# Pacing of the indirect DMAs that the GpSimd queue issues: chunk gathers, row gathers, first-edge scatters and the final node gathers

A Trainium2 kernel in raw Bass, reviewed for correctness before it was run.

## The reference

~~~python
import numpy as np
import jax
import jax.numpy as jnp
def _softmax(x, axis=-1):
    return jax.nn.softmax(x, axis=axis)
def _gelu(x):
    return jax.nn.gelu(x, approximate=True)
def _silu(x):
    return jax.nn.silu(x)
def _sigmoid(x):
    return jax.nn.sigmoid(x)
def _layernorm(x, axis=-1, eps=1e-05):
    m = jnp.mean(x, axis=axis, keepdims=True)
    v = jnp.var(x, axis=axis, keepdims=True)
    return (x - m) / jnp.sqrt(v + eps)
def _scatter_add(tgt, idx, src, axis=0):
    return tgt.at[idx].add(src)
def _segment_sum(src, seg, n):
    return jax.ops.segment_sum(src, seg, n)
kernel_name = 'mk_gnn_preln_d1_gnn_r32_a4e86e'
def setup_inputs(seed: int=0):
    np.random.seed(seed)
    _w = jnp.asarray
    def _rec_inputs():
        import jax
        import jax.numpy as jnp
        _gk = jax.random.key(seed)
        x = -0.0005121 + 1.001 * jax.random.normal(jax.random.fold_in(_gk, 1), (3125, 32), jnp.float32)
        _s = jax.random.randint(jax.random.fold_in(_gk, 2), (50000,), 0, 3125, jnp.int32)
        _d = jax.random.randint(jax.random.fold_in(_gk, 3), (50000,), 0, 3125, jnp.int32)
        _loop = jnp.arange(3125, dtype=jnp.int32)
        src = jnp.concatenate([_s, _d, _loop])
        dst = jnp.concatenate([_d, _s, _loop])
        _o = jnp.argsort(dst, stable=True)
        src = src[_o]
        dst = dst[_o]
        edge_attr_32 = -5.3897e-05 + 0.999841 * jax.random.normal(jax.random.fold_in(_gk, 12), (103125, 32), jnp.float32)
        return (x, src, dst, edge_attr_32)
    x, src, dst, edge_attr_32 = _rec_inputs()
    def _L0_gnn_setup():
        import jax, jax.numpy as jnp
        import numpy as np
        N = 3125
        E = 25000
        H = 4
        D = 32
        NL = 3
        DN = 32
        DE = 32
        def _egat_layer(nf, ef, src, dst, W_ni, W_nj, W_fij, W_node, attn, bias):
            f_ni = nf @ W_ni
            f_nj = nf @ W_nj
            f_fij = ef @ W_fij
            f_out = f_ni[src] + f_nj[dst] + f_fij + bias
            f_out = jax.nn.leaky_relu(f_out, 0.2).reshape(-1, H, D)
            e = jnp.einsum('ehd,hd->eh', f_out, attn)
            emax = jax.ops.segment_max(e, dst, num_segments=N)
            a = jnp.exp(e - emax[dst])
            denom = jax.ops.segment_sum(a, dst, num_segments=N)
            a = a / denom[dst]
            h = (nf @ W_node).reshape(-1, H, D)
            m = h[src] * a[:, :, None]
            h_out = jax.ops.segment_sum(m, dst, num_segments=N)
            return (h_out, f_out)
        key = jax.random.key(seed)
        ks = jax.random.split(key, 10)
        s = 1.0 / np.sqrt(DN)
        inp = {'nf': jax.random.normal(ks[0], (N, DN), jnp.float32), 'ef': jax.random.normal(ks[1], (E, DE), jnp.float32), 'src': jax.random.randint(ks[2], (E,), 0, N, jnp.int32), 'dst': jax.random.randint(ks[3], (E,), 0, N, jnp.int32), 'W_ni': jax.random.normal(ks[4], (NL, DN, H * D), jnp.float32) * s, 'W_nj': jax.random.normal(ks[5], (NL, DN, H * D), jnp.float32) * s, 'W_fij': jax.random.normal(ks[6], (NL, DE, H * D), jnp.float32) * s, 'W_node': jax.random.normal(ks[7], (NL, DN, H * D), jnp.float32) * s, 'attn': jax.random.normal(ks[8], (NL, H, D), jnp.float32) * s, 'bias': jnp.zeros((NL, H * D), jnp.float32)}
        return inp
    _L0_gnn_all = _L0_gnn_setup()
    _L0_gnn_in = {k: v for k, v in _L0_gnn_all.items() if k in ('W_ni', 'W_nj', 'W_fij', 'W_node', 'attn', 'bias')}
    del _L0_gnn_all
    return {'x': x, 'src': src, 'dst': dst, 'edge_attr_32': edge_attr_32, 'L0_gnn_W_ni': _L0_gnn_in['W_ni'], 'L0_gnn_W_nj': _L0_gnn_in['W_nj'], 'L0_gnn_W_fij': _L0_gnn_in['W_fij'], 'L0_gnn_W_node': _L0_gnn_in['W_node'], 'L0_gnn_attn': _L0_gnn_in['attn'], 'L0_gnn_bias': _L0_gnn_in['bias']}
def reference(x, src, dst, edge_attr_32, L0_gnn_W_ni, L0_gnn_W_nj, L0_gnn_W_fij, L0_gnn_W_node, L0_gnn_attn, L0_gnn_bias):
    import jax
    import jax.numpy as jnp
    def _L0_gnn_ref(nf, ef, src, dst, W_ni, W_nj, W_fij, W_node, attn, bias):
        import jax, jax.numpy as jnp
        import numpy as np
        N = 3125
        E = 25000
        H = 4
        D = 32
        NL = 3
        DN = 32
        DE = 32
        def _egat_layer(nf, ef, src, dst, W_ni, W_nj, W_fij, W_node, attn, bias):
            f_ni = nf @ W_ni
            f_nj = nf @ W_nj
            f_fij = ef @ W_fij
            f_out = f_ni[src] + f_nj[dst] + f_fij + bias
            f_out = jax.nn.leaky_relu(f_out, 0.2).reshape(-1, H, D)
            e = jnp.einsum('ehd,hd->eh', f_out, attn)
            emax = jax.ops.segment_max(e, dst, num_segments=N)
            a = jnp.exp(e - emax[dst])
            denom = jax.ops.segment_sum(a, dst, num_segments=N)
            a = a / denom[dst]
            h = (nf @ W_node).reshape(-1, H, D)
            m = h[src] * a[:, :, None]
            h_out = jax.ops.segment_sum(m, dst, num_segments=N)
            return (h_out, f_out)
        for l in range(NL):
            nfh, efh = _egat_layer(nf, ef, src, dst, W_ni[l], W_nj[l], W_fij[l], W_node[l], attn[l], bias[l])
            nf = nfh.mean(axis=1)
            ef = efh.mean(axis=1)
        return nf
    h = jnp.maximum(_layernorm(x, axis=-1), 0.0)
    x = x + _L0_gnn_ref(h, edge_attr_32, src, dst, L0_gnn_W_ni, L0_gnn_W_nj, L0_gnn_W_fij, L0_gnn_W_node, L0_gnn_attn, L0_gnn_bias)
    return x
_drawn_inputs = setup_inputs
def setup_inputs(seed=0):
    import zlib
    import numpy as np
    out = dict(_drawn_inputs(seed))
    spreads = {'L0_gnn_bias': (0.0, 0.8)}
    factors = {'edge_attr_32': 8.0,
     'L0_gnn_W_ni': 8.0,
     'L0_gnn_W_nj': 8.0,
     'L0_gnn_W_fij': 8.0,
     'L0_gnn_attn': 8.0}
    for name, (base, spread) in spreads.items():
        noise = np.random.default_rng([zlib.crc32(name.encode()), seed]).standard_normal(out[name].shape)
        drawn = base * np.exp(spread * noise) if base else spread * noise
        out[name] = jnp.asarray(drawn.astype(out[name].dtype))
    for name, factor in factors.items():
        out[name] = (out[name] * factor).astype(out[name].dtype)
    return out
~~~

## The kernel before

This version passed the check below.

Parts that the change does not touch are left out, as marked.

~~~python
from contextlib import ExitStack
import concourse.bass as bass
from concourse import mybir
F32 = mybir.dt.float32
I32 = mybir.dt.int32
ALU = mybir.AluOpType
ACT = mybir.ActivationFunctionType
AX = mybir.AxisListType
P = 128
GT = 4
SB = 16
SUBS = 3
SUP = SB * SUBS
RING = 3
BIG = 1e38
FAR = float(1 << 20)
SLOPE = 0.2
def egat_kernel(nc, x, src, dst, edge_attr, W_ni, W_nj, W_fij, W_node, attn, bias, out):
    N, D = x.shape
    E = src.shape[0]
    L, H, _ = attn.shape
    HD = H * D
    C = D + 1
    K = C + 2 * D
    DST0, EF0 = C, C + D
    NG = -(-E // (P * GT))
    T = NG * GT
    NS = -(-T // SUP)
    NB = -(-T // SB)
    GB = SB // GT
    GS = SUP // GT
    FULL = E // T
    REST = E - FULL * T
    NQ = 125
    NCOL = N // NQ
    M = H + D
    W1 = SB + 1
    CH = C * H
    UR = CH + H
    HALF = [(0, D // 2), (D // 2, C)]
    assert NQ * NCOL == N and HD == P and FULL < P and E < P * T and NB == NS * SUBS
    def sup_w(s):
        return min(SUP, T - s * SUP)
    def sub_w(b):
        return min(SB, T - b * SB)
    def groups_to(q):
        l, s = divmod(q, NS)
        return l * NG + min((s + 1) * GS, NG)
    def scores_to(k):
        l, b = divmod(k, NB)
        return l * NG + min((b + 1) * GB, NG)
    nf_tab = nc.dram_tensor("nf_tab", (N, D), F32, kind="Internal").ap()
    ef_tab = nc.dram_tensor("ef_tab", (P * T, D), F32, kind="Internal").ap()
    edge_first = nc.dram_tensor("edge_first", (P * T, D), F32, kind="Internal").ap()
    u_tab = nc.dram_tensor("u_tab", (P * T, UR), F32, kind="Internal").ap()
    dst_tab = nc.dram_tensor("dst_tab", (P, T), F32, kind="Internal").ap()
    run_tab = nc.dram_tensor("run_tab", (N + 1, 1), F32, kind="Internal").ap()
    FULL16 = FULL // 16 * 16
    whole = [slice(a, b) for a, b in ((0, FULL16), (FULL16, FULL)) if b > a]
    NW = len(whole)
    ef_blk = ef_tab.rearrange("(p t) d -> p (t d)", t=T)
    first_blk = edge_first.rearrange("(p t) d -> p (t d)", t=T)
    u_blk = u_tab.rearrange("(p t) c -> p (t c)", t=T)
    attr_blk = edge_attr[0:FULL * T, :].rearrange("(p t) d -> p t d", t=T)
    with ExitStack() as ctx:
        def sb(name, shape, dt=F32):
            return ctx.enter_context(nc.sbuf_tensor(name, shape, dt))
        def ps(name, shape):
            return ctx.enter_context(nc.psum_tensor(name, shape, F32))
        def sem(name):
            return ctx.enter_context(nc.semaphore(name))
        rows = [sb(f"rows{s}", [P, SUP * K]) for s in range(RING)]
        rows3 = [r[:, :].rearrange("p (t k) -> p t k", k=K) for r in rows]
        first_st = [sb(f"first_st{s}", [P, SUP * D]) for s in range(2)]
        first3 = [a[:, :].rearrange("p (t d) -> p t d", d=D) for a in first_st]
        ef_st = [sb(f"ef_st{s}", [P, SUP * D]) for s in range(2)]
        ef_st3 = [a[:, :].rearrange("p (t d) -> p t d", d=D) for a in ef_st]
        ef_new = sb("ef_new", [P, 2 * SUP * D])
        U = [sb(f"U{s}", [P, CH * W1]) for s in range(2)]
        mx = [sb(f"mx{s}", [P, H * W1]) for s in range(2)]
        mx3 = [a[:, :].rearrange("p (t h) -> p t h", h=H) for a in mx]
        up = [sb(f"up{s}", [P, SB * UR]) for s in range(2)]
        up3 = [a[:, :].rearrange("p (t c) -> p t c", c=UR) for a in up]
        sc = [sb(f"sc{s}", [P, H * SB]) for s in range(2)]
        sc3 = [a[:, :].rearrange("p (t h) -> p t h", h=H) for a in sc]
        e_dec = [sb(f"e_dec{s}", [P, H * W1]) for s in range(2)]
        ed3 = [a[:, :].rearrange("p (t h) -> p t h", h=H) for a in e_dec]
        e_wt = [sb(f"e_wt{s}", [P, H * SB]) for s in range(2)]
        xT = [sb(f"xT{s}", [P, GT * P]) for s in range(2)]
        f_low2 = sb("f_low", [P, 2 * GT * P])
        f_low = [f_low2[:, y * GT * P:(y + 1) * GT * P] for y in range(2)]
        lr2 = sb("lr", [P, 2 * GT * P])
        lr = [lr2[:, y * GT * P:(y + 1) * GT * P] for y in range(2)]
        src_sb = sb("src_sb", [P, T], I32)
        same = sb("same", [P, T])
        cut = sb("cut", [P, T])
        ident = sb("ident", [P, P])
        nf = sb("nf", [P, NCOL * D])
        nf3 = nf[0:NQ, :].rearrange("q (b d) -> q b d", d=D)
        x_sb = sb("x_sb", [NQ, NCOL * D])
        w_edge = [sb(f"w_edge{l}", [K, HD]) for l in range(L)]
        w_out = [sb(f"w_out{l}", [P, M]) for l in range(L)]
        w_node = [sb(f"w_node{l}", [P, D]) for l in range(L)]
        w_mean = sb("w_mean", [P, L * D])
        first_idx = sb("first_idx", [P, NCOL], I32)
# ... lines 106 to 126 left out
        s4 = s_nd[0:NQ, :].rearrange("q (b d h) -> q b d h", h=H, d=D)
        xT_ps2 = ps("xT_ps", [P, 2 * GT * P])
        xT_ps = [xT_ps2[:, y * GT * P:(y + 1) * GT * P] for y in range(2)]
        f_ps = [ps(f"f_ps{s}", [P, GT * P]) for s in range(2)]
        o_ps = ps("o_ps", [P, GT * P])
        wide_ps = ps("wide_ps", [P, 2 * GT * P])
        dbc = [wide_ps[:, y * GT * P:(y + 1) * GT * P] for y in range(2)]
        wts = dbc[0][:, (C - D // 2) * W1:(C - D // 2) * W1 + H * SB]
        n_ps = wide_ps[0:NQ, 0:NCOL * D]
        runs_ps = ps("runs_ps", [P, GT * P])
        same_b = [runs_ps[:, s * SUP:(s + 1) * SUP] for s in range(2)]
        cut_b = [runs_ps[:, (2 + s) * SUP:(3 + s) * SUP] for s in range(2)]
# ... lines 139 to 149 left out
        slots = [a[:, c * T:(c + 1) * T] for a, n in
                 ((rows[1], SUP * K // T), (rows[2], SUP * K // T), (ef_new, 2 * SUP * D // T),
                  (U[0], CH * W1 // T), (U[1], CH * W1 // T), (z, NCOL * UR // T),
                  (s_nd, NCOL * HD // T), (f_low2, 1), (lr2, 1)) for c in range(n)]
        assert len(slots) >= NCOL
        zeroed = sem("zeroed")
        made = sem("made")
# ... lines 157 to 165 left out
        chunk_idx = sem("chunk_idx")
        chunk_in = [sem(f"chunk_in{w}") for w in range(5)]
        counted = sem("counted")
        run_out = sem("run_out")
# ... lines 170 to 174 left out
        first_clear = sem("first_clear")
        first_out = sem("first_out")
        d1_in = sem("d1_in")
        src_rows = [[sem(f"src_rows{s}_{a}") for a in range(GS)] for s in range(RING)]
        ef_in = [sem(f"ef_in{s}") for s in range(2)]
        ef_clear = sem("ef_clear")
# ... lines 181 to 211 left out
        u_fixed = sem("u_fixed")
        z_in = [sem(f"z_in{a}") for a in range(3)]
        nd = sem("nd")
        s_turned = sem("s_turned")
        sT_ready = sem("sT_ready")
        n_ready = sem("n_ready")
        x_out = sem("x_out")
        groups = [range(g, min(g + GT, NCOL)) for g in range(0, NCOL, GT)]
        parts = [range(0, 2), range(2, 4), range(4, len(groups))]
        part_cols = [range(groups[p[0]][0], groups[p[-1]][-1] + 1) for p in parts]
        col_part = [a for a, cols in enumerate(part_cols) for _ in cols]
        NPART = len(parts)
        assert part_cols[2][0] * D == GT * P
        JS, NDS = 11, 3 * NPART
        WAVES = 5
        WCOLS = NCOL // WAVES
        DB = NQ
        DSTEP = -(-D // (GS - 3))
        WI = 16 * (5 + H)
        ENDJ = NG + 8
        REST_SUPS = -(-REST // SUP)
        def ef_loads(q):
            if q >= NS:
                return 1
            return NW + 1 if q < REST_SUPS else NW
        def ef_in_count(q):
            return 16 * sum(ef_loads(a) for a in range(q % 2, q + 1, 2))
        def visits(q, a):
            return sum((v % NS) * GS + a < NG for v in range(q % RING, q + 1, RING))
        def carry_of(u, w):
            return u[:, 0:CH * (w + 1)].rearrange("p (c t h) -> p c t h", t=w + 1, h=H)
        def ef_stores_to(q):
            return 16 * (q // 2 + 1)
        with nc.Block() as block:
            @block.sync
            def _(eng):
# ... lines 248 to 250 left out
                def load_first(q):
                    s = q % NS
                    if q >= 2:
                        eng.wait_ge(dst_spread, (q - 1) * D)
                    eng.wait_ge(first_out, (q // NS + 1) * 16 * NCOL)
                    eng.dma_start(first_st[q % 2][:, 0:sup_w(s) * D],
                                  first_blk[:, s * SUP * D:(s * SUP + sup_w(s)) * D]
                                  ).then_inc(first_in[q % 2], 16)
                def load_ef(q):
                    l, s = divmod(q, NS)
                    w, to = sup_w(s), ef_st3[q % 2]
                    if q >= 2:
# ... lines 263 to 274 left out
                    else:
                        eng.wait_ge(ef_out[(q - NS) % 2], ef_stores_to(q - NS))
                        eng.dma_start(ef_st[q % 2][:, 0:w * D],
                                      ef_blk[:, s * SUP * D:(s * SUP + w) * D]
                                      ).then_inc(ef_in[q % 2], 16)
                def store_ef(q):
                    s = q % NS
                    w = sup_w(s)
                    eng.wait_ge(ef_ready, groups_to(q))
                    eng.dma_start(ef_blk[:, s * SUP * D:(s * SUP + w) * D],
                                  ef_new[:, (q % 2) * SUP * D:(q % 2 * SUP + w) * D]
                                  ).then_inc(ef_out[q % 2], 16)
                def store_u(k):
                    b = k % NB
                    eng.wait_ge(up_ready, 2 * k + 2)
                    w = sub_w(b)
                    eng.dma_start(u_blk[:, b * SB * UR:(b * SB + w) * UR], up[k % 2][:, 0:w * UR]
                                  ).then_inc(u_out[k % 2], 16)
                eng.dma_start(x_sb[:, :],
                              x.rearrange("(q b) d -> q (b d)", b=NCOL)).then_inc(x_in, 16)
                dst2 = dst[0:FULL * T].rearrange("(p t) -> p t", t=T)
                src2 = src[0:FULL * T].rearrange("(p t) -> p t", t=T)
                eng.wait_ge(zeroed, 3)
                for a in whole:
                    eng.dma_start(dcol[a, 1:T + 1], dst2[a, :]).then_inc(dst_in, 16)
                eng.dma_start(dcol[FULL:FULL + 1, 1:REST + 1],
                              dst[FULL * T:E].rearrange("(p t) -> p t", p=1)).then_inc(dst_in, 16)
                for a in whole:
                    eng.dma_start(dcol[a.start + 1:a.stop + 1, 0:1], dst2[a, T - 1:T],
                                  allow_slow_non_contiguous=True).then_inc(dst_in, 16)
                for a in whole:
                    eng.dma_start(src_sb[a, :], src2[a, :]).then_inc(src_in, 16)
                eng.dma_start(src_sb[FULL:FULL + 1, 0:REST],
                              src[FULL * T:E].rearrange("(p t) -> p t", p=1)).then_inc(src_in, 16)
                eng.wait_ge(prep, 1)
                eng.dma_start(dst_tab[:, :], up[1][:, 1:T + 1]).then_inc(dst_out, 16)
                eng.wait_ge(nf_ready, NPART)
                store_nf()
                eng.wait_ge(w_made, 1)
                for l in range(L):
                    eng.dma_start(w_edge[l][0:D, :], W_ni[l, :, :]).then_inc(w_in, 16)
                    eng.dma_start(w_edge[l][D:C, :], bias[l:l + 1, :]).then_inc(w_in, 16)
                    eng.dma_start(w_edge[l][DST0:EF0, :], W_nj[l, :, :]).then_inc(w_in, 16)
                    eng.dma_start(w_edge[l][EF0:K, :], W_fij[l, :, :]).then_inc(w_in, 16)
                    for h in range(H):
                        eng.dma_start(w_out[l][h * D:(h + 1) * D, h:h + 1],
                                      attn[l, h:h + 1, :].rearrange("a d -> d a"),
                                      allow_slow_non_contiguous=True).then_inc(w_in, 16)
                    eng.dma_start(w_node[l][:, :],
                                  W_node[l, :, :].rearrange("c (h d) -> (c h) d", h=H)
                                  ).then_inc(w_in, 16)
                eng.wait_ge(ef_clear, 1)
                load_ef(0)
                load_ef(1)
                eng.wait_ge(prep, 13)
                eng.dma_start(run_tab[0:N, :].rearrange("(q b) o -> q (b o)", b=NCOL),
                              rden[0:NQ, 0:NCOL]).then_inc(run_out, 16)
                eng.dma_start(run_tab[N:N + 1, :], u_end[0:1, 0:1]).then_inc(run_out, 16)
                eng.wait_ge(run_out, 32)
                eng.dma_start(rden[0:NQ, NCOL:2 * NCOL],
                              run_tab[1:N + 1, :].rearrange("(q b) o -> q (b o)", b=NCOL)
                              ).then_inc(run_in, 16)
                for l in range(L):
                    q0, k0 = l * NS, l * NB
                    load_first(q0)
                    load_first(q0 + 1)
                    for s in range(NS):
                        if s and l < L - 1:
                            store_ef(q0 + s - 1)
                        if s + 2 < NS:
                            load_first(q0 + s + 2)
                            load_ef(q0 + s + 2)
                        for b in range(max(SUBS * s - 2, 0), SUBS * s + 1):
                            store_u(k0 + b)
                    if l < L - 1:
                        store_ef(q0 + NS - 1)
                    for b in range(SUBS * (NS - 1) + 1, NB):
                        store_u(k0 + b)
                    if l < L - 1:
                        load_ef(q0 + NS)
                        load_ef(q0 + NS + 1)
                        eng.wait_ge(nf_ready, (l + 2) * NPART)
                        store_nf()
                eng.wait_ge(nf_ready, (L + 1) * NPART + 1)
                eng.dma_start(out.rearrange("(q b) d -> q (b d)", b=NCOL), x_sb[:, :]
                              ).then_inc(x_out, 16)
                eng.wait_ge(x_out, 16)
            @block.gpsimd
            def _(eng):
                eng.iota(jw[:, 0:P].bitcast(I32), pattern=[[1, P]], base=0, channel_multiplier=-1
                         ).then_inc(made, 1)
                eng.iota(first_idx[:, :], pattern=[[1, NCOL]], base=0, channel_multiplier=NCOL
                         ).then_inc(made, 1)
                eng.iota(end_get[:, :], pattern=[[0, 1]], base=0, channel_multiplier=T
                         ).then_inc(made, 1)
                eng.wait_ge(dst_out, 16)
                eng.wait_ge(chunk_idx, 1)
                eng.wait_ge(normed, 9)
                for b in range(NCOL):
                    eng.indirect_dma_start(slots[b], None, dst_tab[:, :],
                                           bass.IndirectOffsetOnAxis(
                                               ap=last_idx[:, b:b + 1], axis=0)
                                           ).then_inc(chunk_in[b // WCOLS], 16)
                def gather_cols(l, cols):
                    for t in cols:
                        q, c = l * NS + t // SUP, t % SUP
                        if c == 0 and q >= RING:
                            eng.wait_ge(prod_done, (q - RING + 1) * SUBS)
                        if t == SUP and l == 0:
                            eng.wait_ge(counted, NCOL)
                        eng.indirect_dma_start(rows[q % RING][:, c * K:c * K + D], None,
                                               nf_tab[:, :],
                                               bass.IndirectOffsetOnAxis(
                                                   ap=src_sb[:, t:t + 1], axis=0)
                                               ).then_inc(src_rows[q % RING][c // GT], 16)
                def scatter_first(l):
                    for b in range(NCOL):
                        if b == part_cols[col_part[b]][0]:
                            eng.wait_ge(nf_ready, l * NPART + (col_part[b] + 1))
                        eng.indirect_dma_start(edge_first[:, :],
                                               bass.IndirectOffsetOnAxis(
                                                   ap=first_idx[:, b:b + 1], axis=0),
                                               nf[:, b * D:(b + 1) * D], None,
                                               bounds_check=P * T - 1, oob_is_err=False
                                               ).then_inc(first_out, 16)
                def gather_d1(l):
                    eng.wait_ge(tab_out, l * 16 + 16)
                    eng.indirect_dma_start(nf_d1[:, :], None, nf_tab[:, :],
                                           bass.IndirectOffsetOnAxis(ap=d1_idx[:, 0:1], axis=0)
                                           ).then_inc(d1_in, 16)
                eng.wait_ge(tab_out, 16)
                eng.wait_ge(src_in, 16 * (NW + 1))
                HEADC = 24
                gather_cols(0, range(HEADC))
                eng.wait_ge(run_out, 32)
                eng.wait_ge(prep, 14)
                eng.indirect_dma_start(m_in[:, 0:1], None, run_tab[:, :],
                                       bass.IndirectOffsetOnAxis(ap=d1_idx[:, 0:1], axis=0)
                                       ).then_inc(run_end_in, 16)
                eng.wait_ge(prep, 28)
                gather_d1(0)
                eng.wait_ge(first_clear, 16 * NS)
                scatter_first(0)
                gather_cols(0, range(HEADC, T))
                for l in range(L):
                    if l:
                        scatter_first(l)
                        gather_d1(l)
                        gather_cols(l, range(T))
                    kk = (l + 1) * NB
                    eng.wait_ge(u_out[0], 16 * ((kk + 1) // 2))
                    eng.wait_ge(u_out[1], 16 * (kk // 2))
                    eng.indirect_dma_start(u_end[:, :], None, u_tab[:, :],
                                           bass.IndirectOffsetOnAxis(ap=end_get[:, 0:1], axis=0)
                                           ).then_inc(end_in, 16)
                    eng.wait_ge(j, l * JS + JS)
                    eng.indirect_dma_start(u_tab[:, :],
                                           bass.IndirectOffsetOnAxis(ap=end_put[:, 0:1], axis=0),
                                           u_end[:, :], None,
                                           bounds_check=P * T - 1, oob_is_err=False
                                           ).then_inc(u_fixed, 16)
                    eng.wait_ge(u_fixed, l * 16 + 16)
                    for b in range(NCOL):
                        eng.indirect_dma_start(z[:, b * UR:(b + 1) * UR], None,
                                               u_tab[:, :],
                                               bass.IndirectOffsetOnAxis(
                                                   ap=last_idx[:, b:b + 1], axis=0)
                                               ).then_inc(z_in[col_part[b]], 16)
            @block.tensor
            def _(eng):
                eng.wait_ge(prep, 3)
                eng.transpose(f_ps[0][:, 0:P], jwT[:, 0:P], ident[:, :]).then_inc(lasts_t, 1)
                for l in range(L):
                    n0 = l * NG
                    def turn(g):
                        n, y = n0 + g, (n0 + g) % 2
                        q, a = l * NS + g // GS, g % GS
                        if a == 0:
                            eng.wait_ge(dst_spread, (q + 1) * D)
                            eng.wait_ge(ef_put, q + 1)
                        eng.wait_ge(src_rows[q % RING][a], visits(q, a) * 16 * GT)
                        if n >= 2:
                            eng.wait_ge(xT_ready, n - 1)
                        else:
                            eng.wait_ge(counted, NCOL)
                        for u in range(GT):
                            mm = eng.transpose(xT_ps[y][0:K, u * P:(u + 1) * P],
                                               rows3[q % RING][:, a * GT + u, :], ident[:, :])
                        mm.then_inc(turned, 1)
                    def edges(g):
                        n, y = n0 + g, (n0 + g) % 2
                        eng.wait_ge(xT_ready, n + 1)
                        if n >= 2:
                            eng.wait_ge(lr_ready, n - 1)
                        eng.matmul(f_ps[y][:, :], w_edge[l][:, :], xT[y][0:K, :],
                                   start=True, stop=True).then_inc(f_ready, 1)
                    def scores(g):
                        n, y = n0 + g, (n0 + g) % 2
                        eng.wait_ge(lr_ready, n + 1)
                        if n:
                            eng.wait_ge(sc_ready, n)
                            eng.wait_ge(ef_ready, min(n, (L - 1) * NG))
                        m = M if l < L - 1 else H
                        for u in range(GT):
                            mm = eng.matmul(o_ps[:, u * m:(u + 1) * m],
                                            lr[y][:, u * P:(u + 1) * P], w_out[l][:, 0:m],
                                            start=True, stop=True)
                        mm.then_inc(o_ready, 1)
                    eng.wait_ge(w_in, L * WI)
                    for g in range(-2, NG):
                        if g + 2 < NG:
                            turn(g + 2)
                        if 0 <= g + 1 < NG:
                            edges(g + 1)
                        if g >= 0:
                            scores(g)
                    eng.wait_ge(m_wide, (l + 1) * H)
                    for h in range(H):
                        mm = eng.transpose(f_ps[0][:, h * P:(h + 1) * P],
                                           m_spread[:, h * P:(h + 1) * P], ident[:, :])
                    mm.then_inc(m_turned, 1)
                    eng.wait_ge(j, l * JS + 4)
                    for h in range(H):
                        mm = eng.transpose(f_ps[1][:, h * P:(h + 1) * P],
                                           jw[:, h * P:(h + 1) * P], ident[:, :])
                    mm.then_inc(jw_turned, 1)
                    eng.wait_ge(j, l * JS + 5)
                    last = ((l + 1) * NB - 1) % 2
                    eng.wait_ge(up_ready, 2 * (l + 1) * NB)
                    for h in range(H):
                        mm = eng.matmul(o_ps[:, h * C:(h + 1) * C], jwT[:, h * P:(h + 1) * P],
                                        up3[last][:, sub_w(NB - 1) - 1, 0:CH]
                                        .rearrange("p (c h) -> p h c", h=H)[:, h, :],
                                        start=True, stop=True)
                    mm.then_inc(u_in_ready, 1)
                    def node_turn(n):
                        for a, p in enumerate(parts):
                            if n == p[0]:
                                eng.wait_ge(nd, l * NDS + 3 * (a + 1))
                        if n >= 2:
                            eng.wait_ge(sT_ready, l * len(groups) + (n - 1))
                        for u, b in enumerate(groups[n]):
                            mm = eng.transpose(xT_ps[n % 2][:, u * DB:(u + 1) * DB],
                                               s_nd[0:NQ, b * HD:(b + 1) * HD],
                                               ident[0:NQ, 0:NQ])
                        mm.then_inc(s_turned, 1)
                    for n in range(len(groups)):
                        if any(n == p[0] for p in parts):
                            node_turn(n)
                        if not any(n == p[-1] for p in parts):
                            node_turn(n + 1)
                        eng.wait_ge(sT_ready, l * len(groups) + (n + 1))
                        for u, b in enumerate(groups[n]):
                            mm = eng.matmul(n_ps[:, b * D:(b + 1) * D],
# ... lines 529 to 533 left out
            def _(eng):
                eng.wait_ge(normed, 6)
                eng.activation(var, var, ACT.Sqrt).then_inc(rooted, 1)
                eng.wait_ge(zeroed, 4)
                for s in range(NS):
                    eng.dma_start(first_blk[:, s * SUP * D:(s * SUP + sup_w(s)) * D],
                                  first_st[0][:, 0:sup_w(s) * D]
                                  ).then_inc(first_clear, 16)
                eng.wait_ge(counted, NCOL)
                for l in range(L):
                    n0 = l * NG
                    def put_ef(s):
                        q, w = l * NS + s, sup_w(s)
                        eng.wait_ge(ef_in[q % 2], ef_in_count(q))
                        if q >= RING:
                            eng.wait_ge(turned, groups_to(q - RING))
                        eng.activation(rows3[q % RING][:, 0:w, EF0:K], ef_st3[q % 2][:, 0:w, :],
                                       ACT.Copy).then_inc(ef_put, 1)
                    def take_xT(g):
# ... lines 553 to 565 left out
                    def take_scores(g):
                        n = n0 + g
                        k, i = l * NB + g // GB, g % GB
                        q, a = l * NS + g // GS, g % GS
                        m = M if l < L - 1 else H
                        if i == 0 and k >= 2:
                            eng.wait_ge(prod_done, k - 1)
                        eng.wait_ge(o_ready, n + 1)
                        o3 = o_ps[:, 0:GT * m].rearrange("p (t m) -> p t m", m=m)
                        eng.activation(sc3[k % 2][:, i * GT:(i + 1) * GT, :], o3[:, :, 0:H],
                                       ACT.Copy).then_inc(sc_ready, 1)
                        if l < L - 1:
                            if a == 0 and q >= 2:
                                eng.wait_ge(ef_out[q % 2], ef_stores_to(q - 2))
                            c = ((q % 2) * SUP + a * GT) * D
                            eng.activation(ef_new[:, c:c + GT * D]
                                           .rearrange("p (t d) -> p t d", d=D),
                                           o3[:, :, H:M], ACT.Copy).then_inc(ef_ready, 1)
# ... lines 584 to 611 left out
                    for g in range(-2, ENDJ):
                        k, i = l * NB + g // GB - 1, g % GB
                        mine = g >= GB and g // GB - 1 < NB
                        if mine and i == 3:
                            widen(k, 2)
                            widen(k, 3)
# ... lines 618 to 621 left out
                        if 0 <= g < NG:
                            take_scores(g)
                        if mine and i == 0:
                            weigh(k)
                            widen(k, 0)
                            widen(k, 1)
                        if g + 1 == NG - 1:
                            lower(g + 1)
                        if i == 1 and g >= 2 * GB and g // GB - 2 < NB:
                            lay_out(k - 1)
                        if g >= 0 and g % GS == 2 and g // GS + 1 < NS:
                            put_ef(g // GS + 1)
                    eng.wait_ge(j, l * JS + 3)
                    eng.activation(jw[:, :], jw[:, :], ACT.Exp).then_inc(j_exp1, 1)
                    eng.wait_ge(j, l * JS + 8)
                    eng.activation(j_wts[:, :, :], j_exp[:, :, :], ACT.Exp).then_inc(j_exp2, 1)
                    for n in range(len(groups)):
                        w = len(groups[n]) * DB
                        eng.wait_ge(s_turned, l * len(groups) + (n + 1))
                        if n >= 2:
                            eng.wait_ge(n_ready, l * len(groups) + (n - 1))
                        eng.activation(xT[n % 2][:, 0:w], xT_ps[n % 2][:, 0:w], ACT.Copy
                                       ).then_inc(sT_ready, 1)
            @block.vector
            def _(eng):
# ... lines 647 to 729 left out
                for b in range(NCOL):
                    if b % WCOLS == 0:
                        eng.wait_ge(chunk_in[b // WCOLS], 16 * WCOLS)
                    if b:
                        eng.wait_ge(counted, b)
# ... lines 735 to 782 left out
                for l in range(L):
                    n0, k0, q0 = l * NG, l * NB, l * NS
                    sums0 = k0
                    def slice_b(s):
# ... lines 787 to 794 left out
                    def spread_dst(s, ds):
                        q = q0 + s
                        if ds[0] == 0:
                            eng.wait_ge(first_in[q % 2], 16 * (q // 2 + 1))
                            if s == 0:
                                eng.wait_ge(d1_in, l * 16 + 16)
                            else:
                                eng.wait_ge(dst_spread, q * D)
                            if q >= RING:
                                eng.wait_ge(turned, groups_to(q - RING))
                        w = sup_w(s)
                        eng.wait_ge(sliced, 2 * q + 2)
                        for d in ds:
                            before = (nf_d1[:, d:d + 1] if s == 0 else
                                      rows3[(q - 1) % RING][:, SUP - 1, DST0 + d:DST0 + d + 1])
                            eng.tensor_tensor_scan(rows3[q % RING][:, 0:w, DST0 + d],
                                                   same_b[q % 2][:, 0:w],
                                                   first3[q % 2][:, 0:w, d], before,
# ... lines 813 to 850 left out
                    def product(b):
                        k, s, w = k0 + b, (k0 + b) % 2, sub_w(b)
                        i = b % SUBS
                        r = (q0 + b // SUBS) % RING
                        u4 = carry_of(U[s], w)
                        if k:
# ... lines 857 to 887 left out
                    for g in range(-1, ENDJ):
# ... lines 889 to 891 left out
                        if 0 <= b < NB:
                            if i == 0:
                                soften(b)
                            elif i == 1:
                                product(b)
                                if g == NG - 1:
                                    leaky(g)
                            elif i == 2:
                                add_up(b, 0)
                                add_up(b, 1)
                            else:
                                add_up(b, 2)
                                add_up(b, 3)
                        if 0 <= g < NG and g // GS + 1 < NS:
                            s, a = g // GS + 1, g % GS
                            if a == 0:
                                slice_b(s)
                            ds = range(a * DSTEP, min((a + 1) * DSTEP, D))
                            if len(ds):
                                spread_dst(s, ds)
                    last = ((l + 1) * NB - 1) % 2
# ... lines 913 to 957 left out
                    rden3 = rden[0:NQ, :].rearrange("q (b h) -> q b h", h=H)
                    for a, cols in enumerate(part_cols):
                        c, n = slice(cols[0], cols[-1] + 1), len(cols)
                        eng.wait_ge(z_in[a], (l + 1) * 16 * n)
                        eng.reciprocal(rden3[:, c, :], z3[:, c, HD:HD + H]).then_inc(nd, 1)
                        eng.wait_ge(nd, l * NDS + (3 * a + 1))
# ... lines 964 to 968 left out
                        eng.tensor_tensor(s4[:, c, :, :],
                                          z3[:, c, 0:HD].rearrange("q b (d h) -> q b d h", h=H),
                                          wide(rden3[:, c, :]
                                               .rearrange("q b (o h) -> q b o h", o=1),
                                               [NQ, n, D, H]), ALU.mult).then_inc(nd, 1)
                        eng.wait_ge(n_ready, l * len(groups) + (parts[a][-1] + 1))
                        eng.tensor_copy(nf3[:, c, :],
                                        n_ps[:, c.start * D:c.stop * D]
# ... lines 977 to 980 left out
_INS = ['x', 'src', 'dst', 'edge_attr_32', 'L0_gnn_W_ni', 'L0_gnn_W_nj', 'L0_gnn_W_fij',
        'L0_gnn_W_node', 'L0_gnn_attn', 'L0_gnn_bias']
def kernel(**inputs):
# ... lines 984 to 989 left out
    for name in _INS:
        a = _np.ascontiguousarray(inputs[name])
        arrays[f"in_{name}_dram"] = a
        args.append(nc.dram_tensor(f"in_{name}_dram", a.shape, _mybir.dt.from_np(a.dtype),
                                   kind="ExternalInput").ap())
    args.append(nc.dram_tensor("out_0_dram", inputs['x'].shape, _mybir.dt.float32,
# ... lines 996 to 1000 left out
~~~

## The change

The kernel issues long runs of indirect DMAs from GpSimd without waiting, so many descriptors can pile up on one queue. The change bounds that backlog. `pace` and the wait before the `z` gathers let about `QUEUED = 4` older transfers of a run stay outstanding, and `pace_group` holds each four-column row gather until the group two before it has landed. All new waits are on completion semaphores that already exist, so no data path, index or buffer changes.

~~~diff
--- before.py
+++ after.py
@@ -11,8 +11,9 @@
 SB = 16
 SUBS = 3
 SUP = SB * SUBS
 RING = 3
+QUEUED = 4
 BIG = 1e38
 FAR = float(1 << 20)
 SLOPE = 0.2
 def egat_kernel(nc, x, src, dst, edge_attr, W_ni, W_nj, W_fij, W_node, attn, bias, out):
@@ -366,12 +367,24 @@
                 eng.iota(first_idx[:, :], pattern=[[1, NCOL]], base=0, channel_multiplier=NCOL
                          ).then_inc(made, 1)
                 eng.iota(end_get[:, :], pattern=[[0, 1]], base=0, channel_multiplier=T
                          ).then_inc(made, 1)
+                def pace(landed, count):
+                    if count > QUEUED:
+                        eng.wait_ge(landed, 16 * (count - QUEUED))
+                def pace_group(l, g):
+                    if g >= 2:
+                        q, a = l * NS + (g - 2) // GS, (g - 2) % GS
+                        eng.wait_ge(src_rows[q % RING][a], visits(q, a) * 16 * GT)
+                    elif g == 1 and l:
+                        eng.wait_ge(d1_in, (l + 1) * 16)
+                    elif l:
+                        eng.wait_ge(first_out, (l + 1) * 16 * NCOL - 32)
                 eng.wait_ge(dst_out, 16)
                 eng.wait_ge(chunk_idx, 1)
                 eng.wait_ge(normed, 9)
                 for b in range(NCOL):
+                    pace(chunk_in[b // WCOLS], b % WCOLS)
                     eng.indirect_dma_start(slots[b], None, dst_tab[:, :],
                                            bass.IndirectOffsetOnAxis(
                                                ap=last_idx[:, b:b + 1], axis=0)
                                            ).then_inc(chunk_in[b // WCOLS], 16)
@@ -379,8 +392,10 @@
                     for t in cols:
                         q, c = l * NS + t // SUP, t % SUP
                         if c == 0 and q >= RING:
                             eng.wait_ge(prod_done, (q - RING + 1) * SUBS)
+                        if c % GT == 0:
+                            pace_group(l, t // GT)
                         if t == SUP and l == 0:
                             eng.wait_ge(counted, NCOL)
                         eng.indirect_dma_start(rows[q % RING][:, c * K:c * K + D], None,
                                                nf_tab[:, :],
@@ -390,8 +405,9 @@
                 def scatter_first(l):
                     for b in range(NCOL):
                         if b == part_cols[col_part[b]][0]:
                             eng.wait_ge(nf_ready, l * NPART + (col_part[b] + 1))
+                        pace(first_out, l * NCOL + b)
                         eng.indirect_dma_start(edge_first[:, :],
                                                bass.IndirectOffsetOnAxis(
                                                    ap=first_idx[:, b:b + 1], axis=0),
                                                nf[:, b * D:(b + 1) * D], None,
@@ -434,8 +450,11 @@
                                            bounds_check=P * T - 1, oob_is_err=False
                                            ).then_inc(u_fixed, 16)
                     eng.wait_ge(u_fixed, l * 16 + 16)
                     for b in range(NCOL):
+                        a, n = col_part[b], b - part_cols[col_part[b]][0]
+                        if n > QUEUED:
+                            eng.wait_ge(z_in[a], 16 * (l * len(part_cols[a]) + n - QUEUED))
                         eng.indirect_dma_start(z[:, b * UR:(b + 1) * UR], None,
                                                u_tab[:, :],
                                                bass.IndirectOffsetOnAxis(
                                                    ap=last_idx[:, b:b + 1], axis=0)
~~~

## The check

The check is the build for the chip, then a run in the instruction-level simulator with its race detector on. The run must end, and the outputs must be finite and agree with the reference within bounds. The ways it can end:

A. it passes
B. a data race: two accesses to the same memory (SBUF, PSUM or DRAM) that nothing orders, a PSUM bank conflict among them
C. a semaphore race: a wait that different increments can meet, or an increment or clear that is not ordered with a wait and can change what the wait sees
D. deadlock or hang: instructions wait on each other for ever, whether the build finds the cycle, the simulator stops, or the run times out
E. NaN or inf turns up in an output or on the way
F. wrong values: finite, but they differ from the reference by more than the check allows
G. a read of memory that was never written or still holds another tile's data, or an access out of bounds
H. the build refuses the kernel: no space, an operand or instruction that the hardware rules do not allow, or a check of the builder such as low-precision accumulation
I. the chip stops the program with an error

## The review, before the run

Only GpSimd's instruction stream changes, and only by added waits. No address, shape, dtype or arithmetic moves. Values, uninitialised reads, operand legality and space therefore stay as in the version that passed. Added waits cannot remove an ordering between data accesses either. What remains is deadlock and the soundness of the new waits.

**Sizes.** E = 103125 gives NG = 202, T = 808, NS = 17, NB = 51 and NCOL = 25. The parts hold 8, 8 and 9 columns, WCOLS = 5 and GS = 12.

**Deadlock.** Every new wait names increments of DMAs that GpSimd has already issued.
- `pace(first_out, l * NCOL + b)` asks for `16 * (count - 4)` after `count` scatters.
- The `z` wait asks for `n - 4` of the `n` already issued in that part.
- `pace_group` for g >= 2 waits for group g-2. Those four gathers come earlier in the same stream, also across the split at `HEADC = 24`.
- `d1_in` at `(l + 1) * 16` follows `gather_d1(l)`.

None of these depends on another engine's later progress. Safe.

**`src_rows` in `pace_group`.** Each (slot, group) pair has its own semaphore. The target `visits(q, a) * 16 * GT` is everything issued to it so far. The next visit to the slot is later in the same stream and behind `prod_done`. T = 808 is exactly 202 groups of 4, so the last group is full. Exact and safe.

**`d1_in`.** There is one DMA per layer, and the wait is for the full total. Safe.

**`chunk_in`.** `pace(chunk_in[b // WCOLS], b % WCOLS)` gets a count of at most 4, and the test is `count > QUEUED`. No wait is ever emitted there. Harmless.

**`first_out`.** This is the doubtful place. In `scatter_first(0)`, at b = 5, five scatters (b = 0..4) have been issued on one semaphore, and nothing has waited for any of them. The new wait is `first_out >= 16`, while those five can contribute up to 80.

The Trainium skill's "DMA: Bandwidth & Descriptors" says that each transfer's 16 arrives as separate +1s from engines that finish independently. It adds that a threshold shared by transfers in flight can be filled by a later one, and advises one semaphore per in-flight slot. So 16 can be met by scatter 0, by scatter 3, or by a mixture.

The same holds for b = 6..24. In layer 1, counts 25..29 ask for 336..400, which layer 0 has already met. Count 30 asks for 416 with five new scatters outstanding, and the ambiguity returns. The wait `(l + 1) * 16 * NCOL - 32` at group 0 of layers 1 and 2 is of the same kind: 768 of 800, with any increments making up the missing 32.

**`z_in`.** At l = 0, n = 5, the wait is `z_in[0] >= 16` with five gathers in flight on that semaphore. It recurs for n = 5..7 in parts 0 and 1, and n = 5..8 in part 2.

**Does it matter when no data hangs on these waits?** The consumers still wait for full totals: `load_first` for `16 * NCOL` per layer, and vector for `(l + 1) * 16 * n`. The numbers would come out right. A detector that judges the wait itself can still refuse it, because which increments satisfied it is not determined.

The old code consistently avoids such waits. `chunk_in` is split into five semaphores, `z_in` into three and `src_rows` into one per group. `w_in` is awaited at `L * WI` at once rather than per layer. Each visible DMA wait on these semaphores, and on `first_out`, asks for everything that can have been issued to its semaphore. The change breaks that discipline for `first_out` and `z_in`.

The one escape is a simulator that treats DMAs of one GpSimd queue as completing in order. The skill says such DMAs are not ordered.

**Least trust:** `pace(first_out, l * NCOL + b)` in `scatter_first`, first reached as a real wait at l = 0, b = 5.

Chances: A 26%, B 3%, C 64%, D 3%, E 0%, F 1%, G 1%, H 1%, I 1%.

Forecast: C.

## The result

The version failed with a semaphore race.

~~~text
SemaphoreRace: Pool (I-984) waits for semaphore $125 first_out >= 16, which can be met by Pool (I-969) (incremented it to 16) and also by Pool (I-981) (incremented it to 80): on hardware the wait may pass after either.
~~~

## The repair

A later version passed the same check. Against the failing version:

~~~diff
--- before.py
+++ after.py
@@ -6,19 +6,19 @@
 ALU = mybir.AluOpType
 ACT = mybir.ActivationFunctionType
 AX = mybir.AxisListType
 P = 128
 GT = 4
 SB = 16
 SUBS = 3
 SUP = SB * SUBS
 RING = 3
-QUEUED = 4
+LEAD = 8
 BIG = 1e38
 FAR = float(1 << 20)
 SLOPE = 0.2
 def egat_kernel(nc, x, src, dst, edge_attr, W_ni, W_nj, W_fij, W_node, attn, bias, out):
     N, D = x.shape
     E = src.shape[0]
     L, H, _ = attn.shape
     HD = H * D
     C = D + 1
@@ -86,18 +86,19 @@
         sc3 = [a[:, :].rearrange("p (t h) -> p t h", h=H) for a in sc]
         e_dec = [sb(f"e_dec{s}", [P, H * W1]) for s in range(2)]
         ed3 = [a[:, :].rearrange("p (t h) -> p t h", h=H) for a in e_dec]
         e_wt = [sb(f"e_wt{s}", [P, H * SB]) for s in range(2)]
         xT = [sb(f"xT{s}", [P, GT * P]) for s in range(2)]
         f_low2 = sb("f_low", [P, 2 * GT * P])
         f_low = [f_low2[:, y * GT * P:(y + 1) * GT * P] for y in range(2)]
         lr2 = sb("lr", [P, 2 * GT * P])
         lr = [lr2[:, y * GT * P:(y + 1) * GT * P] for y in range(2)]
+        rest = sb("rest", [P, 32])
         src_sb = sb("src_sb", [P, T], I32)
         same = sb("same", [P, T])
         cut = sb("cut", [P, T])
         ident = sb("ident", [P, P])
         nf = sb("nf", [P, NCOL * D])
         nf3 = nf[0:NQ, :].rearrange("q (b d) -> q b d", d=D)
         x_sb = sb("x_sb", [NQ, NCOL * D])
         w_edge = [sb(f"w_edge{l}", [K, HD]) for l in range(L)]
         w_out = [sb(f"w_out{l}", [P, M]) for l in range(L)]
@@ -160,18 +161,19 @@
         x_in = sem("x_in")
         w_in = sem("w_in")
         w_made = sem("w_made")
         prep = sem("prep")
         lasts_t = sem("lasts_t")
         rooted = sem("rooted")
         dst_out = sem("dst_out")
         chunk_idx = sem("chunk_idx")
         chunk_in = [sem(f"chunk_in{w}") for w in range(5)]
+        rested = sem("rested")
         counted = sem("counted")
         run_out = sem("run_out")
         run_in = sem("run_in")
         run_end_in = sem("run_end_in")
         normed = sem("normed")
         nf_ready = sem("nf_ready")
         tab_out = sem("tab_out")
         first_clear = sem("first_clear")
         first_out = sem("first_out")
@@ -362,57 +364,49 @@
                 eng.wait_ge(x_out, 16)
             @block.gpsimd
             def _(eng):
                 eng.iota(jw[:, 0:P].bitcast(I32), pattern=[[1, P]], base=0, channel_multiplier=-1
                          ).then_inc(made, 1)
                 eng.iota(first_idx[:, :], pattern=[[1, NCOL]], base=0, channel_multiplier=NCOL
                          ).then_inc(made, 1)
                 eng.iota(end_get[:, :], pattern=[[0, 1]], base=0, channel_multiplier=T
                          ).then_inc(made, 1)
-                def pace(landed, count):
-                    if count > QUEUED:
-                        eng.wait_ge(landed, 16 * (count - QUEUED))
-                def pace_group(l, g):
-                    if g >= 2:
-                        q, a = l * NS + (g - 2) // GS, (g - 2) % GS
-                        eng.wait_ge(src_rows[q % RING][a], visits(q, a) * 16 * GT)
-                    elif g == 1 and l:
-                        eng.wait_ge(d1_in, (l + 1) * 16)
-                    elif l:
-                        eng.wait_ge(first_out, (l + 1) * 16 * NCOL - 32)
                 eng.wait_ge(dst_out, 16)
                 eng.wait_ge(chunk_idx, 1)
                 eng.wait_ge(normed, 9)
                 for b in range(NCOL):
-                    pace(chunk_in[b // WCOLS], b % WCOLS)
                     eng.indirect_dma_start(slots[b], None, dst_tab[:, :],
                                            bass.IndirectOffsetOnAxis(
                                                ap=last_idx[:, b:b + 1], axis=0)
                                            ).then_inc(chunk_in[b // WCOLS], 16)
+                rests = [0]
                 def gather_cols(l, cols):
                     for t in cols:
                         q, c = l * NS + t // SUP, t % SUP
                         if c == 0 and q >= RING:
                             eng.wait_ge(prod_done, (q - RING + 1) * SUBS)
-                        if c % GT == 0:
-                            pace_group(l, t // GT)
+                        n = l * NG + t // GT
+                        if c % GT == 0 and n >= LEAD:
+                            eng.wait_ge(turned, n - LEAD + 1)
                         if t == SUP and l == 0:
                             eng.wait_ge(counted, NCOL)
                         eng.indirect_dma_start(rows[q % RING][:, c * K:c * K + D], None,
                                                nf_tab[:, :],
                                                bass.IndirectOffsetOnAxis(
                                                    ap=src_sb[:, t:t + 1], axis=0)
                                                ).then_inc(src_rows[q % RING][c // GT], 16)
+                        rests[0] += 1
+                        eng.memset(rest[:, :], 0).then_inc(rested, 1)
+                        eng.wait_ge(rested, rests[0])
                 def scatter_first(l):
                     for b in range(NCOL):
                         if b == part_cols[col_part[b]][0]:
                             eng.wait_ge(nf_ready, l * NPART + (col_part[b] + 1))
-                        pace(first_out, l * NCOL + b)
                         eng.indirect_dma_start(edge_first[:, :],
                                                bass.IndirectOffsetOnAxis(
                                                    ap=first_idx[:, b:b + 1], axis=0),
                                                nf[:, b * D:(b + 1) * D], None,
                                                bounds_check=P * T - 1, oob_is_err=False
                                                ).then_inc(first_out, 16)
                 def gather_d1(l):
                     eng.wait_ge(tab_out, l * 16 + 16)
                     eng.indirect_dma_start(nf_d1[:, :], None, nf_tab[:, :],
@@ -445,21 +439,18 @@
                                            ).then_inc(end_in, 16)
                     eng.wait_ge(j, l * JS + JS)
                     eng.indirect_dma_start(u_tab[:, :],
                                            bass.IndirectOffsetOnAxis(ap=end_put[:, 0:1], axis=0),
                                            u_end[:, :], None,
                                            bounds_check=P * T - 1, oob_is_err=False
                                            ).then_inc(u_fixed, 16)
                     eng.wait_ge(u_fixed, l * 16 + 16)
                     for b in range(NCOL):
-                        a, n = col_part[b], b - part_cols[col_part[b]][0]
-                        if n > QUEUED:
-                            eng.wait_ge(z_in[a], 16 * (l * len(part_cols[a]) + n - QUEUED))
                         eng.indirect_dma_start(z[:, b * UR:(b + 1) * UR], None,
                                                u_tab[:, :],
                                                bass.IndirectOffsetOnAxis(
                                                    ap=last_idx[:, b:b + 1], axis=0)
                                                ).then_inc(z_in[col_part[b]], 16)
             @block.tensor
             def _(eng):
                 eng.wait_ge(prep, 3)
                 eng.transpose(f_ps[0][:, 0:P], jwT[:, 0:P], ident[:, :]).then_inc(lasts_t, 1)
~~~

## Which parts matter

Each of these was run through the same check:

- only the part of the repair at lines 95 to 169 (from `src_sb = sb("src_sb", [P, T], I32)`) of the failing version: failed with a semaphore race, as before
- only the part of the repair at lines 391 to 391 (from `def gather_cols(l, cols):`) of the failing version: failed with a semaphore race, as before
- only the part of the repair at lines 409 to 456 (from `pace(first_out, l * NCOL + b)`) of the failing version: failed with a semaphore race, as before

## Why

**The fault.** The change adds waits for part of the increments that several in-flight DMAs make to one semaphore. The tool stopped on this line of `scatter_first`:

`pace(first_out, l * NCOL + b)`

`pace` emits `eng.wait_ge(landed, 16 * (count - QUEUED))` once `count > QUEUED`. With `QUEUED = 4`, b = 0..4 of layer 0 emit nothing. At b = 5 the count is 5 and the wait is `first_out >= 16`. No other trip of `pace` on `first_out` asks for 16, so I-984 is this wait.

Five scatters have been issued by then, each with `.then_inc(first_out, 16)`, and GpSimd has waited for none of them. Their total is 80. The message gives both ends: I-969 brings the semaphore to 16 and I-981 brings it to 80. Nothing orders the five completions, so passing the wait does not say which scatter landed.

**The same form elsewhere.** The `z` loop waits for `n - QUEUED` gathers of a part once n of them have been issued in the layer: `z_in[0] >= 16` at n = 5, with five in flight. `pace_group` waits for `first_out` at `(l + 1) * 16 * NCOL - 32`, which is 768 of 800 in layer 1. The printed message names neither of these.

**What the part runs decide.** The part at lines 409 to 456 removes the `pace(first_out, ...)` call and the `z_in` waits, and it still failed with a semaphore race. The reported wait is gone in that run, so another wait raced.

The waits still emitted are those of `pace_group`. Its `src_rows` wait asks for every increment issued so far to that semaphore, the same target that the tensor engine's `turn` already used in the passing version. Its `d1_in` wait asks for the full count of one DMA per layer. By elimination the `- 32` wait is left. That run's message is not printed, so this is inference.

The part at lines 95 to 169 only adds `rest` and `rested`. The part at line 391 only adds `rests = [0]`. Neither touches a racing wait, and both failed.

**What the repair does.** It deletes `pace` and `pace_group` with their calls, and the `z_in` waits. No added wait for part of an in-flight DMA total remains, so the race is cured and not hidden.

Scatters and `z` gathers go back to being unpaced within a run, as in the first passing version. Row gathers are paced by `eng.wait_ge(turned, n - LEAD + 1)`. The tensor engine raises `turned` by 1 per group in program order, so one increment meets each threshold. That group's `turn` has itself waited for the full `src_rows` count.

**Lines that do not bear on the race.** `rest`, `rested`, the `memset` after each gather and `LEAD` belong to the new pacing. Dropping `pace(chunk_in[b // WCOLS], b % WCOLS)` changes nothing, because its count never exceeds 4 and it emitted no wait.

**Smaller repair, not run.** Remove the `pace(first_out, ...)` call and the `z_in` waits, and delete the `- 32` wait or raise it to `(l + 1) * 16 * NCOL`. The `src_rows` and `d1_in` waits could stay.

**Not settled.** No run shows whether the `z_in` waits alone would be refused, or that the `- 32` wait is the only one left after the third part.

## On a chip

The ambiguity is real on a chip: the Trainium skill's "DMA: Bandwidth & Descriptors" says each transfer's 16 arrives as separate +1s from engines that finish independently, so 16 can be reached before any one scatter has fully landed. By the code these waits only throttle issue, and the consumers still wait for full totals (`16 * NCOL` per layer for `first_out`), so the expected harm is a looser backlog bound and not wrong data. No chip run is shown.

## The review in hindsight

The review was right, and it named the exact wait as the place of least trust: `scatter_first`, "first reached as a real wait at l = 0, b = 5". The deciding step was to count issued against awaited increments: five scatters outstanding, a threshold of 16, "up to 80". The tool printed the same two numbers.

It then separated two questions, whether data hangs on the wait and whether the wait itself is determined. That kept the intact consumer waits from turning the forecast into a pass.

It also flagged `(l + 1) * 16 * NCOL - 32` as the same kind, "768 of 800". The third part run makes that matter, because a semaphore race was still found with the `pace(first_out, ...)` call and the `z_in` waits removed. Clearing the `src_rows` and `d1_in` waits is what leaves the `- 32` wait as the suspect. No real flaw shows.

## What to carry to other kernels

When a change adds a throttle on a DMA completion semaphore, count at each wait how many DMAs on that semaphore are issued and not yet waited for. If the threshold is above what is already known to have landed and below the full issued total, and nothing orders the completions of the outstanding DMAs, different increments can meet it, even where no data depends on the wait. Wait for the full issued total, use one semaphore per in-flight slot, or pace on a semaphore that one engine raises by 1 in program order after it has itself waited for the transfers' full total. After removing the reported wait, look for others of the same form: here a semaphore race was still found with the reported one gone.
